# A change to a kernel

A Trainium2 kernel in Tile for eight cores. Each change is traced through the code before it is run; then its result is given, and at the end why.

## The inputs

From the reference program:

~~~python
kernel_name = 'mk_conv_attn_hybrid_d2_conv_nchw256_bb8e4e'
~~~

The reference program's inputs, by name, type and shape, before any split over the cores:

~~~text
x: bfloat16 [8, 256, 64, 64]
L0_conv_W_reduce: bfloat16 [64, 256]
L0_conv_W_proj: bfloat16 [256, 64]
L1_attn_W_qkv: bfloat16 [256, 384]
L1_attn_W_out: bfloat16 [128, 256]
L1_attn_b_out: bfloat16 [256]
L1_ffn_gate_w: bfloat16 [256, 8]
L1_ffn_gate_b: bfloat16 [8]
L1_ffn_w1: bfloat16 [8, 256, 1024]
L1_ffn_b1: bfloat16 [8, 1024]
L1_ffn_w2: bfloat16 [8, 1024, 256]
L1_ffn_b2: bfloat16 [8, 256]
~~~

## The kernel

This version passes the check below. Parts that the changes do not touch are left out, as marked.

~~~python
from contextlib import ExitStack
import numpy as np
import ml_dtypes
from concourse import mybir
import concourse.bass as bass
from concourse.bass_types import dram_disjoint_views
from concourse.libnrt import PhysicalAddress, get_dma_mask_from_physical, logical_to_physical_core_id
F32 = mybir.dt.float32
BF = mybir.dt.bfloat16
I32 = mybir.dt.int32
U32 = mybir.dt.uint32
ACT = mybir.ActivationFunctionType
ALU = mybir.AluOpType
AX = mybir.AxisListType.X
ET = mybir.EngineType
bf16 = ml_dtypes.bfloat16
SEGS = [(0, 4), (4, 8), (12, 8), (20, 8), (28, 4)]
NSEG = len(SEGS)
CH = 512
NSLOT = 1024 + CH
CAPT = 5120.0
def input_shard_spec():
    return {"x": (("core_a", "core_b", "hbm"), None, None, None)}
def _aug_tables():
    tok = np.arange(4096)
# ... lines 26 to 39 left out
    qa[24:40] = np.where(np.minimum(d, 16 - d) > 3, -128.0, 0.0)
    return ka.astype(bf16), qa.astype(bf16)
def _npad():
    rot = (np.arange(4096) + 64) % 4096
    y, x = rot // 64, rot % 64
    ny = np.minimum(y + 3, 63) - np.maximum(y - 3, 0) + 1
    nx = np.minimum(x + 3, 63) - np.maximum(x - 3, 0) + 1
    return (49 - ny * nx).astype(np.float32).reshape(32, 128).T.copy()
def kernel(tc, ins, outs):
    nc = tc.nc
    PE, V, S, G = nc.tensor, nc.vector, nc.scalar, nc.gpsimd
# ... lines 51 to 68 left out
    xd = [nc.dram_tensor(f"xd{s}", (128 * n, 256), BF) for s, (_, n) in enumerate(SEGS)]
    yd = [nc.dram_tensor(f"yd{s}", (128 * n, 256), BF) for s, (_, n) in enumerate(SEGS)]
    S.preload_act_table_set("natural_log_exp_and_others")
    with tc.sbuf_pool(name="const", bufs=1) as cp, tc.sbuf_pool(name="small", bufs=2) as sp:
        PS = {}
        def psf(shape, name):
            t = PS["p"].tile([128, 512], F32, name=name, tag="ps")
            return t
        def psb(name):
            t = PS["p"].tile([128, 1024], BF, name=name, tag="ps")
            return t
        cb = cp.tile([128, 384], BF, name="cb")
        cf = cp.tile([128, 256], F32, name="cf")
# ... lines 82 to 84 left out
        mk = cp.tile([128, 8], F32, name="mk")
        x1t = cp.tile([128, 32, 256], BF, name="x1t")
        w1s = cp.tile([128, 8, 2, 1024], BF, name="w1s")
        w2s = cp.tile([128, 8, 8, 256], BF, name="w2s")
        b1s = cp.tile([128, 64], F32, name="b1s")
        b2s = cp.tile([128, 16], F32, name="b2s")
        bo = cp.tile([128, 256], BF, name="bo")
        bog = cp.tile([128, 8], F32, name="bog")
        sumg = cp.tile([128, 8], F32, name="sumg")
        gb = cp.tile([128, 8], BF, name="gb")
        G1 = cp.tile([128, 32, 8], F32, name="G1")
        LG = cp.tile([128, 32, 8], F32, name="LG")
        oh = cp.tile([128, 32, 8], BF, name="oh")
        prb = cp.tile([128, 32], F32, name="prb")
        posn = cp.tile([128, 32], F32, name="posn")
        scl = cp.tile([128, 32], F32, name="scl")
        rstd1 = cp.tile([128, 32], F32, name="rstd1")
        mv2 = cp.tile([128, 32, 2], F32, name="mv2")
        rstd2 = cp.tile([128, 32], F32, name="rstd2")
        nmr = cp.tile([128, 32], F32, name="nmr")
        eps5 = cp.tile([128, 1], F32, name="eps5")
        V.memset(eps5[:], 1e-5)
        segc = cp.tile([128, NSEG, 8], F32, name="segc")
        slot = cp.tile([128, 32], U32, name="slot")
        ireg = cp.tile([1, NSEG, 20], I32, name="ireg")
        Mb = cp.tile([128, 2, 264], BF, name="Mb")
        with tc.sbuf_pool(name="xp", bufs=1) as xp:
            x1c = xp.tile([128, 2, 4096], BF, name="x1c")
            xn2 = None
            with tc.sbuf_pool(name="ab", bufs=1) as ap, tc.sbuf_pool(name="pt", bufs=9) as ptp, \
                    tc.sbuf_pool(name="w", bufs=2) as wp, tc.psum_pool(name="ps", bufs=8) as pp:
                PS["p"] = pp
                xe = ap.tile([128, 2, 4160], BF, name="xe")
                xh = [x[0, h * 128:(h + 1) * 128].rearrange("c h w -> c (h w)") for h in range(2)]
                wr = ap.tile([64, 256], BF, name="wr")
                wpj = ap.tile([128, 2, 64], BF, name="wpj")
                KA = ap.tile([105, 4096], BF, name="KA")
                QA = ap.tile([105, 4096], BF, name="QA")
                wqkv = ap.tile([128, 2, 384], BF, name="wqkv")
                wout = ap.tile([128, 264], BF, name="wout")
                gw = ap.tile([128, 2, 9], BF, name="gw")
                boc = ap.tile([128, 2], BF, name="boc")
                b1r = ap.tile([64, 128], BF, name="b1r")
                b2r = ap.tile([16, 128], BF, name="b2r")
# ... lines 129 to 149 left out
                wrT = ap.tile([128, 2, 64], BF, name="wrT")
# ... lines 151 to 154 left out
                Vt = ap.tile([128, 32, 65], BF, name="Vt")
                V.memset(Vt[:, :, 64:65], 1.0)
                em = ap.tile([128, 32], F32, name="em")
                pad = ap.tile([128, 32], F32, name="pad")
                G.memset(em[:], 0.0)
                crs = [ap.tile([128, 4, 128], BF, name=f"cr{i}") for i in range(2)]
                for i in range(2):
                    G.memset(crs[i][:], 0.0)
                PT = {}
                PTe = [ap.tile([128, 512], BF, name=f"pte{i}") for i in range(2)]
                kv = ap.tile([128, 32, 257], BF, name="kv")
                G.memset(kv[:, :, 256:257], 1.0)
                rmx = ap.tile([128, 4, 128], BF, name="rmx")
                FN = {}
                def feat(g):
# ... lines 170 to 178 left out
                    sq = wp.tile([128, 8, 64], F32, name="sq")
                    S.activation(out=sq[:], in_=t[:].rearrange("p (i r) -> p i r", i=8), func=ACT.Square)
                    ss = sp.tile([128, 8], F32, name="ss")
                    V.tensor_reduce(out=ss[:], in_=sq[:], axis=AX, op=ALU.add)
                    sc = sp.tile([128, 8], F32, name="sc")
# ... lines 184 to 186 left out
                    fn = ap.tile([128, 8, 65], BF, name=f"fn{g}")
                    mm = sp.tile([128, 8], F32, name="mm")
# ... lines 189 to 212 left out
                def s_chunk(i):
# ... lines 214 to 218 left out
                    p = PTe[i] if i < 2 else ptp.tile([128, 512], BF, name="pt")
# ... lines 220 to 229 left out
                def st_s(c):
                    for i in range(0 if c == 0 else 4 * c + 2, min(32, 4 * c + 6)):
                        s_chunk(i)
                def st_pv(c):
# ... lines 234 to 242 left out
                    den = sp.tile([128, 4], F32, name="den")
# ... lines 244 to 248 left out
                CT = {}
                XQ = {}
                def st_ct(c):
                    t = psb("crT")
                    for a in range(4):
                        PE.transpose(t[:, a * 128:(a + 1) * 128], crs[c % 2][:, a, :], ident)
                    corrT = wp.tile([128, 512], BF, name="corrT")
                    S.copy(corrT[:], t[:, 0:512])
                    CT[c] = corrT
                def st_x1(c):
# ... lines 259 to 267 left out
                    xq = wp.tile([128, 2, 512], BF, name="xsq")
                    G.tensor_tensor(out=xq[:], in0=x1c[:, :, cs], in1=x1c[:, :, cs], op=ALU.mult)
                    XQ[c] = xq
                def st_tm(c):
# ... lines 272 to 287 left out
                    mean = sp.tile([128, 4], F32, name="mean1")
                    var = sp.tile([128, 4], F32, name="var1")
# ... lines 290 to 315 left out
                wpT = ap.tile([128, 256], BF, name="wpT")
                wqT = ap.tile([128, 256], BF, name="wqT")
                wkv = ap.tile([128, 2, 256], BF, name="wkv")
                woT = ap.tile([128, 2, 128], BF, name="woT")
                bob = ap.tile([128, 2, 128], BF, name="bob")
                def prep1():
                    G.memset(wpT[64:128, :], 0.0)
                    t = psb("tw")
                    for h in range(2):
                        PE.transpose(t[0:64, h * 128:h * 128 + 128], wpj[:, h, :], ident)
                    V.tensor_copy(wpT[0:64, :], t[0:64, 0:256])
                def prep2():
# ... lines 328 to 335 left out
                    qm = sp.tile([128, 1], F32, name="qm")
# ... lines 337 to 397 left out
                mx = sp.tile([128, 1], F32, name="mx")
                V.tensor_reduce(out=mx[:], in_=t[:, 0:128], axis=AX, op=ALU.max)
                dg = ap.tile([128, 128], BF, name="dg")
# ... lines 401 to 403 left out
                mxb = ap.tile([128, 128], BF, name="mxb")
                V.tensor_copy(mxb[:], t[:, 0:128])
                cx = psf(None, "ctx")
                for c in range(8):
                    js = slice(4 * c, 4 * c + 4)
                    ek = ptp.tile([128, 4, 128], BF, name="pt")
# ... lines 410 to 414 left out
                rec = sp.tile([128, 1], F32, name="rec")
                V.reciprocal(out=rec[:], in_=cx[:, 128:129])
                V.tensor_scalar(out=rec[:], in0=rec[:], scalar1=float(32 ** -0.5), scalar2=None, op0=ALU.mult)
                Bm = ap.tile([128, 128], BF, name="Bm")
                V.scalar_tensor_tensor(out=Bm[:], in0=cx[:, 0:128], scalar=rec[:], in1=bmask, op0=ALU.mult, op1=ALU.mult)
                t = psf(None, "t2")
                PE.matmul(t[:, 0:256], Bm[:], wqT[:], start=True, stop=True)
                T2 = ap.tile([128, 256], BF, name="T2")
                V.tensor_copy(T2[:], t[:, 0:256])
                for h in range(2):
                    t = psf(None, "M")
                    PE.matmul(t[:, 0:264], T2[:, h * 128:(h + 1) * 128], wout[:], start=True, stop=True)
                    V.tensor_copy(Mb[:, h, :], t[:, 0:264])
            pin = tc.keep_in_program_order
            with tc.sbuf_pool(name="ff", bufs=1) as fp, tc.sbuf_pool(name="hp", bufs=2) as hp, \
                    tc.sbuf_pool(name="hmp", bufs=3) as hmp, \
                    tc.psum_pool(name="ps2", bufs=3) as pp2, tc.psum_pool(name="psh", bufs=3) as pph, \
                    tc.psum_pool(name="psy", bufs=2) as ppy:
                PS["p"] = pp2
                xTs = [fp.tile([128, 2, NSLOT], BF, name=f"xT{i}") for i in range(2)]
                yTs = [fp.tile([128, 2, NSLOT], BF, name=f"yT{i}") for i in range(2)]
                ys_ = [fp.tile([128, 2, CH], BF, name=f"ys{i}") for i in range(2)]
                def init_pads():
                    for i in range(2):
                        G.memset(ys_[i][:], 0.0)
                        G.memset(xTs[i][:, :, 512:NSLOT], 0.0)
                def b3(a, n):
                    return a.unsqueeze(1).to_broadcast([128, n, 8])
                def b8(a, n):
                    return a.unsqueeze(2).to_broadcast([128, n, 8])
                SM = {}
                def attn(s):
                    j0, TPS = SEGS[s]
                    n8 = TPS * 8
                    js = slice(j0, j0 + TPS)
                    s1 = sp.tile([128, 8], F32, name="s1")[:, 0:TPS]
                    s2 = sp.tile([128, 8], F32, name="s2")[:, 0:TPS]
                    g2 = psf(None, "g2")
                    for i in range(TPS):
                        j = j0 + i
                        xa = [x1c[:, h, 128 * j:128 * j + 128] for h in range(2)]
                        if i % 2 == 0:
                            t = psf(None, "A")
                        tt = t[:, (i % 2) * 256:(i % 2) * 256 + 256]
                        for h in range(2):
                            PE.matmul(tt, xa[h], Mb[:, h, 0:256], start=(h == 0), stop=(h == 1), skip_group_check=True)
                        for h in range(2):
                            PE.matmul(g2[:, i * 8:i * 8 + 8], xa[h], Mb[:, h, 256:264], start=(h == 0), stop=(h == 1), skip_group_check=True)
                        V.scalar_tensor_tensor(out=x1t[:, j, :], in0=tt, scalar=rstd1[:, j:j + 1],
                                               in1=x1t[:, j, :], op0=ALU.mult, op1=ALU.add, accum_out=s1[:, i:i + 1])
                        junk = hp.tile([128, 256], BF, name="junk")
                        S.activation(out=junk[:], in_=x1t[:, j, :], func=ACT.Square, accum_out=s2[:, i:i + 1])
                        yield
                    mean, rs = mv2[:, js, 0], rstd2[:, js]
                    V.tensor_scalar(out=mean, in0=s1[:], scalar1=1.0 / 256, scalar2=None, op0=ALU.mult)
                    msq = sp.tile([128, 8], F32, name="msq")[:, 0:TPS]
                    V.tensor_tensor(out=msq[:], in0=mean, in1=mean, op=ALU.mult)
                    yield
                    V.scalar_tensor_tensor(out=msq[:], in0=s2[:], scalar=1.0 / 256, in1=msq[:], op0=ALU.mult, op1=ALU.subtract)
                    yield
                    V.tensor_scalar(out=msq[:], in0=msq[:], scalar1=0.0, scalar2=None, op0=ALU.max)
                    yield
                    S.activation(out=rs, in_=msq[:], func=ACT.Ln, bias=eps5[:])
                    S.activation(out=rs, in_=rs, func=ACT.Exp, scale=-0.5)
                    V.scalar_tensor_tensor(out=nmr[:, js], in0=mean, scalar=-1.0, in1=rs, op0=ALU.mult, op1=ALU.mult)
                    yield
                    L = LG[:, js, :]
                    tmp = sp.tile([128, 8, 8], F32, name="tmp")[:, 0:TPS, :]
                    V.tensor_tensor(out=tmp[:], in0=g2[:, 0:n8].rearrange("p (a b) -> p a b", b=8), in1=b8(rstd1[:, js], TPS), op=ALU.mult)
                    yield
                    V.tensor_tensor(out=L, in0=G1[:, js, :], in1=tmp[:], op=ALU.add)
                    yield
                    V.tensor_tensor(out=tmp[:], in0=b8(mean, TPS), in1=b3(sumg[:], TPS), op=ALU.mult)
                    yield
                    V.tensor_tensor(out=L, in0=L, in1=tmp[:], op=ALU.subtract)
                    yield
                    V.tensor_tensor(out=L, in0=L, in1=b8(rs, TPS), op=ALU.mult)
                    yield
                    V.tensor_tensor(out=L, in0=L, in1=b3(gb[:], TPS), op=ALU.add)
                    yield
                    mxl = sp.tile([128, 8], F32, name="mxl")[:, 0:TPS]
                    mx8 = sp.tile([128, 8], F32, name="mx8")[:, 0:TPS]
                    V.tensor_reduce(out=mxl[:], in_=L, axis=AX, op=ALU.max)
                    yield
                    V.tensor_tensor(out=tmp[:], in0=L, in1=b8(mxl[:], TPS), op=ALU.is_equal)
                    yield
                    V.tensor_tensor(out=tmp[:], in0=tmp[:], in1=b3(emc, TPS), op=ALU.mult)
                    yield
                    V.tensor_reduce(out=mx8[:], in_=tmp[:], axis=AX, op=ALU.max)
                    yield
                    o = oh[:, js, :]
                    V.tensor_tensor(out=o, in0=b3(emc, TPS), in1=b8(mx8[:], TPS), op=ALU.is_equal)
                    yield
                    os_ = sp.tile([128, 8], BF, name="os")
                    osf = sp.tile([128, 8], F32, name="osf")
                    V.tensor_reduce(out=osf[:], in_=o.rearrange("p a b -> p b a"), axis=AX, op=ALU.add)
                    yield
                    V.tensor_copy(os_[:], osf[:])
                    yield
                    t = psf(None, "rk")
                    PE.matmul(t[:, 0:n8], tri, o, start=True, stop=False, skip_group_check=True)
                    for k in range(TPS - 1):
                        m = TPS - 1 - k
                        PE.matmul(t[:, (k + 1) * 8:n8], ones, oh[:, j0 + k, :].unsqueeze(1).to_broadcast([128, m, 8]),
                                  start=False, stop=(k == TPS - 2), skip_group_check=True)
                    t2 = psf(None, "ct")
                    PE.matmul(t2[:, 0:8], ones, os_[:], start=True, stop=True, skip_group_check=True)
                    PE.matmul(t2[:, 9:16], ones, os_[:, 0:1].to_broadcast([128, 7]), start=True, stop=False, skip_group_check=True)
                    for e in range(1, 7):
                        PE.matmul(t2[:, 9 + e:16], ones, os_[:, e:e + 1].to_broadcast([128, 7 - e]),
                                  start=False, stop=(e == 6), skip_group_check=True)
                    st8 = sp.tile([128, 8], F32, name="st8")
                    V.memset(st8[:, 0:1], 0.0)
                    yield
                    V.tensor_copy(st8[:, 1:8], t2[:, 9:16])
                    yield
                    V.tensor_copy(segc[:, s, :], t2[:, 0:8])
                    yield
                    rk = sp.tile([128, 8, 8], F32, name="rk")[:, 0:TPS, :]
                    V.tensor_tensor(out=rk[:], in0=t[:, 0:n8].rearrange("p (a b) -> p a b", b=8), in1=o, op=ALU.mult)
                    yield
                    V.tensor_reduce(out=posn[:, js], in_=rk[:], axis=AX, op=ALU.add)
                    yield
                    V.tensor_tensor(out=rk[:], in0=o, in1=b3(st8[:], TPS), op=ALU.mult)
                    yield
                    sl = sp.tile([128, 8], F32, name="sl")[:, 0:TPS]
                    V.tensor_reduce(out=sl[:], in_=rk[:], axis=AX, op=ALU.add)
                    yield
                    V.tensor_tensor(out=slot[:, js], in0=sl[:], in1=posn[:, js], op=ALU.add)
                    yield
                    scat = []
                    xn2 = hp.tile([128, 8, 256], BF, name="xn2")
                    for i in range(TPS):
                        j = j0 + i
                        if i % 2:
                            S.activation(out=xn2[:, i, :], in_=x1t[:, j, :], func=ACT.Identity, scale=rstd2[:, j:j + 1], bias=nmr[:, j:j + 1])
                        else:
                            V.tensor_scalar(out=xn2[:, i, :], in0=x1t[:, j, :], scalar1=rstd2[:, j:j + 1], scalar2=nmr[:, j:j + 1], op0=ALU.mult, op1=ALU.add)
                        sc_ = nc.gpsimd.indirect_dma_start(
                            out=xd[s][:, :], out_offset=bass.IndirectOffsetOnAxis(ap=slot[:, j:j + 1], axis=0),
                            in_=xn2[:, i, :], in_offset=None)
                        for p_ in scat:
                            tc.declare_no_dep(sc_.ins, p_.ins, reason="slots are distinct")
                        scat.append(sc_)
                        yield
                    x_ = hp.tile([128, 8, 256], BF, name="xs")
                    ld_ = nc.sync.dma_start(out=x_[:, 0:TPS], in_=xd[s][:, :].rearrange("(i p) d -> p i d", p=128))
                    for p_ in scat:
                        tc.add_manual_dep(ld_.ins, p_.ins.name, mybir.DependencyInfo(
                            mybir.DependencyClass.Sync, mybir.DependencyReason.DATA), reason="all slots written")
                    SM[s] = x_
                    DUMP = TPS * 128
                    cn = segc[0:1, s, :]
                    has = sp.tile([1, 8], F32, name="has")
                    q1 = sp.tile([1, 8], F32, name="q1")
                    V.tensor_scalar(out=has[:], in0=cn, scalar1=0.5, scalar2=None, op0=ALU.is_gt)
                    yield
                    V.tensor_scalar(out=ireg[:, s, 9:17], in0=cn, scalar1=1.0, scalar2=float(CH), op0=ALU.max, op1=ALU.min)
                    yield
                    V.scalar_tensor_tensor(out=q1[:], in0=st8[0:1, :], scalar=float(-DUMP), in1=has[:], op0=ALU.add, op1=ALU.mult)
                    yield
                    V.tensor_scalar(out=ireg[:, s, 0:8], in0=q1[:], scalar1=float(DUMP), scalar2=None, op0=ALU.add)
                    yield
                    if TPS > 4:
                        r3 = sp.tile([1, 3], F32, name="r3")
                        V.tensor_scalar(out=q1[:], in0=cn, scalar1=float(-CH), scalar2=0.0, op0=ALU.add, op1=ALU.max)
                        V.tensor_reduce(out=r3[:, 0:1], in_=q1[:], axis=AX, op=ALU.add)
                        V.tensor_scalar(out=has[:], in0=q1[:], scalar1=0.5, scalar2=None, op0=ALU.is_gt)
                        V.scalar_tensor_tensor(out=q1[:], in0=st8[0:1, :], scalar=float(CH - DUMP), in1=has[:], op0=ALU.add, op1=ALU.mult)
                        V.tensor_reduce(out=r3[:, 1:2], in_=q1[:], axis=AX, op=ALU.add)
                        V.scalar_tensor_tensor(out=q1[:], in0=emc[0:1, :], scalar=-8.0, in1=has[:], op0=ALU.add, op1=ALU.mult)
                        V.tensor_reduce(out=r3[:, 2:3], in_=q1[:], axis=AX, op=ALU.add)
                        V.tensor_scalar(out=ireg[:, s, 17:18], in0=r3[:, 0:1], scalar1=1.0, scalar2=None, op0=ALU.max)
                        V.tensor_scalar(out=ireg[:, s, 8:9], in0=r3[:, 1:2], scalar1=float(DUMP), scalar2=None, op0=ALU.add)
                        V.tensor_scalar(out=ireg[:, s, 18:19], in0=r3[:, 2:3], scalar1=-1.0, scalar2=None, op0=ALU.mult)
                    V.tensor_tensor(out=tmp[:], in0=L, in1=b8(mxl[:], TPS), op=ALU.subtract)
                    yield
                    S.activation(out=tmp[:], in_=tmp[:], func=ACT.Exp)
                    V.tensor_reduce(out=prb[:, js], in_=tmp[:], axis=AX, op=ALU.add)
                    yield
                    V.reciprocal(out=prb[:, js], in_=prb[:, js])
                def load(s):
                    x_, xT = SM[s], xTs[s % 2]
                    TPS = SEGS[s][1]
                    for i in range(0, TPS, 4):
                        t = psb("xTp")
                        t4 = t[:].rearrange("p (h i k) -> p h i k", h=2, i=4)
                        for k in range(4):
                            for h in range(2):
                                pin(PE.transpose(t4[:, h, k, :], x_[:, i + k, h * 128:(h + 1) * 128], ident))
                        o = xT[:, :, i * 128:(i + 4) * 128]
                        ii = t[:].rearrange("p (h i) -> p h i", h=2)
                        if (i // 4) % 2:
                            S.copy(o, ii)
                        else:
                            V.tensor_copy(o, ii)
                        yield
                psr = [PE.shape_register(i) for i in range(4)]
                vsr = [V.shape_register(i) for i in range(4)]
                ssr = [S.shape_register(i) for i in range(4)]
                wr_ = {k: e.alloc_register(f"wreg{k}") for k, e in (("p", PE), ("v", V), ("s", S))}
                IT = {}
                def item_begin(n, s, e):
                    xT = xTs[s % 2]
                    i = n % 4
                    dump = SEGS[s][1] * 128
                    st = nc.values_load(ireg[0:1, s, e:e + 1], engines=[ET.DVE], min_val=0, max_val=dump)
                    for kk, eng, sr in (("p", PE, psr), ("v", V, vsr), ("s", S, ssr)):
                        eng.reg_load(wr_[kk], ireg[0:1, s, 9 + e:10 + e])
                        eng.move_shape([sr[i]], [[(1, wr_[kk])]])
                    xq = hp.tile([128, 2, CH], BF, name="xq")
                    V.tensor_copy(xq[:], xT[:, :, bass.ds(st, CH)])
                    hm = hmp.tile([128, 8, CH], BF, name="hm")
                    if e < 8:
                        bi1, bi2, we = b1s[:, e * 8:e * 8 + 8], b2s[:, e * 2:e * 2 + 2], slice(e, e + 1)
                    else:
                        ev_ = nc.values_load(ireg[0:1, s, 18:19], engines=[ET.DVE], min_val=0, max_val=7)
                        ep = nc.values_load(ireg[0:1, s, 18:19], engines=[ET.PE], min_val=0, max_val=7)
                        bx = sp.tile([128, 10], F32, name="bx")
                        V.tensor_copy(bx[:, 0:8], b1s[:, bass.ds(ev_ * 8, 8)])
                        V.tensor_copy(bx[:, 8:10], b2s[:, bass.ds(ev_ * 2, 2)])
                        bi1, bi2, we = bx[:, 0:8], bx[:, 8:10], bass.ds(ep, 1)
                    IT[n] = dict(s=s, e=e, st=st, xq=xq, hm=hm, b1=bi1, b2=bi2, we=we, a=psr[i], b=vsr[i], c=ssr[i])
                def item_l1(n, f):
                    d = IT[n]
                    t = pph.tile([128, 512], F32, name="H", tag="ps")
                    for h in range(2):
                        PE.matmul(t[:].shape_from_register(d["a"]),
                                  w1s[:, d["we"], h, f * 128:(f + 1) * 128].rearrange("p o c -> p (o c)"),
                                  d["xq"][:, h, :].shape_from_register(d["a"]), start=(h == 0), stop=(h == 1))
                    bi = d["b1"][:, f:f + 1]
                    if f % 2 or f == 4:
                        S.activation(out=d["hm"][:, f, :].shape_from_register(d["c"]), in_=t[:].shape_from_register(d["c"]), func=ACT.Relu, bias=bi)
                    else:
                        V.tensor_scalar(out=d["hm"][:, f, :].shape_from_register(d["b"]), in0=t[:].shape_from_register(d["b"]),
                                        scalar1=bi, scalar2=0.0, op0=ALU.add, op1=ALU.max)
                def item_l2(n, f):
                    d = IT[n]
                    if f == 0:
                        d["Y"] = [ppy.tile([128, 512], F32, name=f"Y{k}", tag="ps") for k in range(2)]
                    for k in range(2):
                        PE.matmul(d["Y"][k][:].shape_from_register(d["a"]),
                                  w2s[:, d["we"], f, k * 128:(k + 1) * 128].rearrange("p o c -> p (o c)"),
                                  d["hm"][:, f, :].shape_from_register(d["a"]), start=(f == 0), stop=(f == 7))
                    if f == 7:
                        yq = ys_[n % 2]
                        t = d["Y"]
                        V.tensor_scalar(out=yq[:, 1, :].shape_from_register(d["b"]), in0=t[1][:].shape_from_register(d["b"]),
                                        scalar1=d["b2"][:, 1:2], scalar2=None, op0=ALU.add)
                        S.activation(out=yq[:, 0, :].shape_from_register(d["c"]), in_=t[0][:].shape_from_register(d["c"]), func=ACT.Identity, bias=d["b2"][:, 0:1])
                        V.tensor_copy(yTs[d["s"] % 2][:, :, bass.ds(d["st"], CH)], yq[:])
                def ydump(s):
                    yT = yTs[s % 2]
                    TPS = SEGS[s][1]
                    ys = hp.tile([128, 8, 256], BF, name="yr")
                    for i in range(0, TPS, 4):
                        t = psb("yTp")
                        t4 = t[:].rearrange("p (k d) -> p k d", k=4)
                        for k in range(4):
                            for h in range(2):
                                PE.transpose(t4[:, k, h * 128:(h + 1) * 128], yT[:, h, (i + k) * 128:(i + k + 1) * 128], ident)
                        if (i // 4) % 2:
                            S.copy(ys[:, i:i + 4, :], t4)
                        else:
                            V.tensor_copy(ys[:, i:i + 4, :], t4)
                        yield
                    nc.sync.dma_start(out=yd[s][:, :].rearrange("(i p) d -> p i d", p=128), in_=ys[:, 0:TPS])
                YG = {}
                def gather(s, c):
                    yg = hp.tile([128, 4, 256], BF, name="yg")
                    for a in range(4):
                        j = SEGS[s][0] + 4 * c + a
                        nc.gpsimd.indirect_dma_start(
                            out=yg[:, a, :], out_offset=None, in_=yd[s][:, :],
                            in_offset=bass.IndirectOffsetOnAxis(ap=slot[:, j:j + 1], axis=0))
                    YG[s, c] = yg
                    yield
                def combine(s, c):
                    yg = YG[s, c]
                    q = SEGS[s][0] // 4 + c
                    oc = hp.tile([128, 1024], BF, name="oc")
                    t = psb("oTp")
                    t4 = t[:].rearrange("p (h k c) -> p h k c", h=2, k=4)
                    for a in range(4):
                        j = 4 * q + a
                        pin(V.scalar_tensor_tensor(out=yg[:, a, :], in0=yg[:, a, :], scalar=scl[:, j:j + 1],
                                                   in1=x1t[:, j, :], op0=ALU.mult, op1=ALU.add))
                        for h in range(2):
                            pin(PE.transpose(t4[:, h, a, :], yg[:, a, h * 128:(h + 1) * 128], ident))
                        yield
                    S.copy(oc[:], t[:])
                    ship(q, oc)
                    yield
                def out_cols(q, o, i):
                    if q < 7:
                        return [(o[..., 64 + 512 * q:576 + 512 * q], i)]
                    return [(o[..., 3648:4096], i[..., 0:448]), (o[..., 0:64], i[..., 448:512])]
                def recv(q, total):
                    cc.wait_inc(sems[q], total, acquire=[xi[q][:, :, :]])
                    for h in range(2):
                        o = out[1:8, h * 128:(h + 1) * 128].rearrange("r c h w -> r c (h w)")
                        for oo, ii in out_cols(q, o, xi[q][:, :, h * 512:(h + 1) * 512]):
                            nc.sync.dma_start(out=oo, in_=ii)
                def ship(q, oc):
                    for arm in tc.SwitchCoreId([ET.Pool, ET.SP]):
                        r = arm.logical % 8
                        node = arm.node_id_4
                        phys = [logical_to_physical_core_id(arm.logical - r + k, node) for k in range(8)]
                        if r == 0:
                            total = sum(bin(get_dma_mask_from_physical(p, phys[0])).count("1") for p in phys[1:])
                            if oc is not None:
                                for h in range(2):
                                    o = out[0, h * 128:(h + 1) * 128].rearrange("c h w -> c (h w)")
                                    for oo, ii in out_cols(q, o, oc[:, h * 512:(h + 1) * 512]):
                                        nc.sync.dma_start(out=oo, in_=ii)
                            if q > 0:
                                recv(q - 1, total)
                        elif oc is not None:
                            dst = PhysicalAddress.from_phys(phys[0], node_id=node)
                            cc.remote_dma(xi[q][r - 1], oc[:], remote_sem=sems[q], pid=dst.pnc, routing_id=dst.rid,
                                          dma_engine_mask=get_dma_mask_from_physical(phys[r], phys[0]))
                def cap_send():
                    tot = sp.tile([128, 8], F32, name="tot")
                    V.tensor_copy(tot[:], segc[:, 0, :])
                    for s in range(1, NSEG):
                        V.tensor_tensor(out=tot[:], in0=tot[:], in1=segc[:, s, :], op=ALU.add)
                    inc = cc.remote_dma_broadcast_einops(ev[:], tot[:], remote_sem=sems[8], repeat="R p f -> S p R f")
                    cc.wait_inc(sems[8], inc, acquire=[ev[:]])
                    yield
                def cap_apply():
                    t = psf(None, "cnt")
                    PE.matmul(t[:, 0:8], ones[64:128, :], oh[64:128, 31, :], start=True, stop=True)
                    r0 = sp.tile([128, 8], F32, name="r0")
                    V.tensor_copy(r0[:], t[:, 0:8])
                    me = sp.tile([128, 8, 8], F32, name="me")
                    V.tensor_tensor(out=me[:], in0=ev[:], in1=mk[:].unsqueeze(2).to_broadcast([128, 8, 8]), op=ALU.mult)
                    for d in (4, 2, 1):
                        V.tensor_tensor(out=me[:, 0:d, :], in0=me[:, 0:d, :], in1=me[:, d:2 * d, :], op=ALU.add)
                    kp = sp.tile([128, 32], F32, name="kp")
                    run = sp.tile([128, 8], F32, name="run")
                    V.tensor_tensor(out=run[:], in0=me[:, 0, :], in1=r0[:], op=ALU.add)
                    for s in range(NSEG):
                        j0, TPS = SEGS[s]
                        js = slice(j0, j0 + TPS)
                        tmp = sp.tile([128, 8, 8], F32, name="tmp")[:, 0:TPS, :]
                        V.tensor_tensor(out=tmp[:], in0=oh[:, js, :], in1=b3(run[:], TPS), op=ALU.mult)
                        if s == NSEG - 1:
                            adj = sp.tile([128, 8], F32, name="adj")
                            V.tensor_tensor(out=adj[64:128, :], in0=me[64:128, 0, :], in1=segc[64:128, s, :], op=ALU.subtract)
                            V.tensor_tensor(out=adj[64:128, :], in0=adj[64:128, :], in1=r0[64:128, :], op=ALU.add)
                            V.tensor_tensor(out=tmp[64:128, TPS - 1, :], in0=oh[64:128, 31, :], in1=adj[64:128, :], op=ALU.mult)
                        yield
                        V.tensor_reduce(out=kp[:, js], in_=tmp[:], axis=AX, op=ALU.add)
                        V.tensor_tensor(out=run[:], in0=run[:], in1=segc[:, s, :], op=ALU.add)
                    V.tensor_tensor(out=kp[:], in0=kp[:], in1=posn[:], op=ALU.add)
                    V.tensor_scalar(out=kp[:], in0=kp[:], scalar1=CAPT - 0.5, scalar2=None, op0=ALU.is_lt)
                    V.tensor_tensor(out=scl[:], in0=kp[:], in1=prb[:], op=ALU.mult)
                ev = cp.tile([128, 8, 8], F32, name="evc")
                xi = [nc.dram_tensor(f"xi{q}", (7, 128, 1024), BF) for q in range(8)]
                stack = ExitStack()
                cc = stack.enter_context(tc.collective(
                    replica_groups=[list(range(8))], shared_outs=[ev[:]] + [t[:, :, :] for t in xi], sems=9))
                sems = cc.sems
                def run(g):
                    for _ in g:
                        pass
                run(attn(0))
                init_pads()
                run(attn(1))
                run(load(0))
                items = [(s, e) for s in range(NSEG) for e in range(8 + (SEGS[s][1] > 4))]
                first = {}
                for n, (s, e) in enumerate(items):
                    first.setdefault(s, n)
                LAG = 2
                st_of = lambda s, e: (first[s] + e - 1) * 8
                bg = [(0, attn(2)), (36, load(1)), (44, attn(3))]
                bg += [(st_of(1, 1) + LAG + 4, ydump(0)), (0, gather(0, 0)), (0, attn(4)), (0, load(2)), (0, cap_send())]
                bg += [(st_of(1, 7), cap_apply()), (st_of(1, 7), combine(0, 0))]
                for s in (1, 2, 3):
                    bg += [(st_of(s + 1, 1) + LAG + 4, ydump(s)), (0, gather(s, 0)), (0, gather(s, 1))]
                    if s < 3:
                        bg += [(st_of(s + 1, 4), load(s + 2))]
                    bg += [(st_of(s + 1, 5), combine(s, 0)), (st_of(s + 1, 7), combine(s, 1))]
                def step(now, force=None):
                    while bg:
                        t0, g = bg[0]
                        if t0 > now and force is None:
                            return
                        try:
                            next(g)
                            if force is None:
                                return
                        except StopIteration:
                            bg.pop(0)
                            if g is force:
                                return
                need = {}
                for t0, g in bg:
                    if g.__name__ == "load":
                        need[len(need) + 1] = g
                item_begin(0, *items[0])
                for f in range(8):
                    item_l1(0, f)
                total = len(items) * 8
                for k in range(total + LAG):
                    i1 = k + 8
                    if i1 < total:
                        n, f = divmod(i1, 8)
                        if f == 0:
                            s, e = items[n]
                            if e == 0 and any(g is need[s] for _, g in bg):
                                step(k, need[s])
                            item_begin(n, s, e)
                        item_l1(n, f)
                    i2 = k - LAG
                    if i2 >= 0:
                        item_l2(*divmod(i2, 8))
                    step(k)
                while bg:
                    step(10 ** 9)
                run(ydump(NSEG - 1))
                run(gather(NSEG - 1, 0))
                run(combine(NSEG - 1, 0))
                ship(8, None)
                stack.close()
~~~

## The check

Each version is built for the chip and then run in the instruction-level simulator with its race detector on. The run must end, and the outputs must be finite and agree with the reference within bounds. A version can fail by a data race, a semaphore race, a deadlock, NaN or inf, wrong values, a read of memory that it has not written, or a refusal by the build. The simulator fills memory that was never written with NaN and refuses most reads of bytes that still belong to an earlier tile. Tile gives a tile its slot at its first write; tiles of one tag take their slots in the order in which the code first writes them, while other ready work may be reordered; a deadlock over slots is found when the kernel is built.

## Change 1, to the kernel above

~~~diff
--- before.py
+++ after.py
@@ -471,37 +471,30 @@
                     V.tensor_tensor(out=msq[:], in0=mean, in1=mean, op=ALU.mult)
                     yield
                     V.scalar_tensor_tensor(out=msq[:], in0=s2[:], scalar=1.0 / 256, in1=msq[:], op0=ALU.mult, op1=ALU.subtract)
-                    yield
                     V.tensor_scalar(out=msq[:], in0=msq[:], scalar1=0.0, scalar2=None, op0=ALU.max)
                     yield
                     S.activation(out=rs, in_=msq[:], func=ACT.Ln, bias=eps5[:])
                     S.activation(out=rs, in_=rs, func=ACT.Exp, scale=-0.5)
                     V.scalar_tensor_tensor(out=nmr[:, js], in0=mean, scalar=-1.0, in1=rs, op0=ALU.mult, op1=ALU.mult)
-                    yield
                     L = LG[:, js, :]
                     tmp = sp.tile([128, 8, 8], F32, name="tmp")[:, 0:TPS, :]
                     V.tensor_tensor(out=tmp[:], in0=g2[:, 0:n8].rearrange("p (a b) -> p a b", b=8), in1=b8(rstd1[:, js], TPS), op=ALU.mult)
                     yield
                     V.tensor_tensor(out=L, in0=G1[:, js, :], in1=tmp[:], op=ALU.add)
-                    yield
                     V.tensor_tensor(out=tmp[:], in0=b8(mean, TPS), in1=b3(sumg[:], TPS), op=ALU.mult)
                     yield
                     V.tensor_tensor(out=L, in0=L, in1=tmp[:], op=ALU.subtract)
-                    yield
                     V.tensor_tensor(out=L, in0=L, in1=b8(rs, TPS), op=ALU.mult)
                     yield
                     V.tensor_tensor(out=L, in0=L, in1=b3(gb[:], TPS), op=ALU.add)
-                    yield
                     mxl = sp.tile([128, 8], F32, name="mxl")[:, 0:TPS]
                     mx8 = sp.tile([128, 8], F32, name="mx8")[:, 0:TPS]
                     V.tensor_reduce(out=mxl[:], in_=L, axis=AX, op=ALU.max)
                     yield
                     V.tensor_tensor(out=tmp[:], in0=L, in1=b8(mxl[:], TPS), op=ALU.is_equal)
-                    yield
                     V.tensor_tensor(out=tmp[:], in0=tmp[:], in1=b3(emc, TPS), op=ALU.mult)
                     yield
                     V.tensor_reduce(out=mx8[:], in_=tmp[:], axis=AX, op=ALU.max)
-                    yield
                     o = oh[:, js, :]
                     V.tensor_tensor(out=o, in0=b3(emc, TPS), in1=b8(mx8[:], TPS), op=ALU.is_equal)
                     yield
@@ -510,7 +503,6 @@
                     V.tensor_reduce(out=osf[:], in_=o.rearrange("p a b -> p b a"), axis=AX, op=ALU.add)
                     yield
                     V.tensor_copy(os_[:], osf[:])
-                    yield
                     t = psf(None, "rk")
                     PE.matmul(t[:, 0:n8], tri, o, start=True, stop=False, skip_group_check=True)
                     for k in range(TPS - 1):
@@ -527,16 +519,13 @@
                     V.memset(st8[:, 0:1], 0.0)
                     yield
                     V.tensor_copy(st8[:, 1:8], t2[:, 9:16])
-                    yield
                     V.tensor_copy(segc[:, s, :], t2[:, 0:8])
                     yield
                     rk = sp.tile([128, 8, 8], F32, name="rk")[:, 0:TPS, :]
                     V.tensor_tensor(out=rk[:], in0=t[:, 0:n8].rearrange("p (a b) -> p a b", b=8), in1=o, op=ALU.mult)
-                    yield
                     V.tensor_reduce(out=posn[:, js], in_=rk[:], axis=AX, op=ALU.add)
                     yield
                     V.tensor_tensor(out=rk[:], in0=o, in1=b3(st8[:], TPS), op=ALU.mult)
-                    yield
                     sl = sp.tile([128, 8], F32, name="sl")[:, 0:TPS]
                     V.tensor_reduce(out=sl[:], in_=rk[:], axis=AX, op=ALU.add)
                     yield
@@ -568,11 +557,9 @@
                     has = sp.tile([1, 8], F32, name="has")
                     q1 = sp.tile([1, 8], F32, name="q1")
                     V.tensor_scalar(out=has[:], in0=cn, scalar1=0.5, scalar2=None, op0=ALU.is_gt)
-                    yield
                     V.tensor_scalar(out=ireg[:, s, 9:17], in0=cn, scalar1=1.0, scalar2=float(CH), op0=ALU.max, op1=ALU.min)
                     yield
                     V.scalar_tensor_tensor(out=q1[:], in0=st8[0:1, :], scalar=float(-DUMP), in1=has[:], op0=ALU.add, op1=ALU.mult)
-                    yield
                     V.tensor_scalar(out=ireg[:, s, 0:8], in0=q1[:], scalar1=float(DUMP), scalar2=None, op0=ALU.add)
                     yield
                     if TPS > 4:
@@ -715,20 +702,20 @@
                         o = out[1:8, h * 128:(h + 1) * 128].rearrange("r c h w -> r c (h w)")
                         for oo, ii in out_cols(q, o, xi[q][:, :, h * 512:(h + 1) * 512]):
                             nc.sync.dma_start(out=oo, in_=ii)
-                def ship(q, oc):
+                def ship(q, oc, got=None):
                     for arm in tc.SwitchCoreId([ET.Pool, ET.SP]):
                         r = arm.logical % 8
                         node = arm.node_id_4
                         phys = [logical_to_physical_core_id(arm.logical - r + k, node) for k in range(8)]
                         if r == 0:
                             total = sum(bin(get_dma_mask_from_physical(p, phys[0])).count("1") for p in phys[1:])
+                            if got is not None:
+                                recv(got, total)
                             if oc is not None:
                                 for h in range(2):
                                     o = out[0, h * 128:(h + 1) * 128].rearrange("c h w -> c (h w)")
                                     for oo, ii in out_cols(q, o, oc[:, h * 512:(h + 1) * 512]):
                                         nc.sync.dma_start(out=oo, in_=ii)
-                            if q > 0:
-                                recv(q - 1, total)
                         elif oc is not None:
                             dst = PhysicalAddress.from_phys(phys[0], node_id=node)
                             cc.remote_dma(xi[q][r - 1], oc[:], remote_sem=sems[q], pid=dst.pnc, routing_id=dst.rid,
@@ -788,29 +775,43 @@
                     first.setdefault(s, n)
                 LAG = 2
                 st_of = lambda s, e: (first[s] + e - 1) * 8
-                bg = [(0, attn(2)), (36, load(1)), (44, attn(3))]
-                bg += [(st_of(1, 1) + LAG + 4, ydump(0)), (0, gather(0, 0)), (0, attn(4)), (0, load(2)), (0, cap_send())]
-                bg += [(st_of(1, 7), cap_apply()), (st_of(1, 7), combine(0, 0))]
-                for s in (1, 2, 3):
-                    bg += [(st_of(s + 1, 1) + LAG + 4, ydump(s)), (0, gather(s, 0)), (0, gather(s, 1))]
-                    if s < 3:
-                        bg += [(st_of(s + 1, 4), load(s + 2))]
-                    bg += [(st_of(s + 1, 5), combine(s, 0)), (st_of(s + 1, 7), combine(s, 1))]
+                def land(q):
+                    ship(None, None, q)
+                    yield
+                lane_a = [(0, attn(2)), (st_of(1, 1), attn(3)), (0, attn(4)), (0, cap_send())]
+                lane_b = [(36, load(1))]
+                for s in range(NSEG - 1):
+                    lane_b += [(st_of(s + 1, 1) + LAG + 4, ydump(s)), (0, gather(s, 0))]
+                    if s == 1:
+                        lane_b += [(st_of(2, 3), cap_apply()), (0, combine(0, 0))]
+                    if SEGS[s][1] > 4:
+                        lane_b.append((0, gather(s, 1)))
+                    if s + 2 < NSEG:
+                        lane_b.append((st_of(s + 1, 4), load(s + 2)))
+                    if s > 0:
+                        q = SEGS[s][0] // 4
+                        lane_b += [(st_of(s + 1, 5), combine(s, 0)), (0, land(q - 1)), (st_of(s + 1, 7), combine(s, 1))]
+                        if s < NSEG - 2:
+                            lane_b.append((0, land(q)))
+                lanes = [lane_a, lane_b]
                 def step(now, force=None):
-                    while bg:
-                        t0, g = bg[0]
-                        if t0 > now and force is None:
-                            return
-                        try:
-                            next(g)
-                            if force is None:
-                                return
-                        except StopIteration:
-                            bg.pop(0)
-                            if g is force:
-                                return
+                    for bg in lanes:
+                        while bg:
+                            t0, g = bg[0]
+                            if t0 > now and force is None:
+                                break
+                            if force is not None and not any(g_ is force for _, g_ in bg):
+                                break
+                            try:
+                                next(g)
+                                if force is None:
+                                    break
+                            except StopIteration:
+                                bg.pop(0)
+                                if g is force:
+                                    break
                 need = {}
-                for t0, g in bg:
+                for t0, g in lane_b:
                     if g.__name__ == "load":
                         need[len(need) + 1] = g
                 item_begin(0, *items[0])
@@ -823,7 +824,7 @@
                         n, f = divmod(i1, 8)
                         if f == 0:
                             s, e = items[n]
-                            if e == 0 and any(g is need[s] for _, g in bg):
+                            if e == 0 and any(g is need[s] for _, g in lane_b):
                                 step(k, need[s])
                             item_begin(n, s, e)
                         item_l1(n, f)
@@ -831,10 +832,11 @@
                     if i2 >= 0:
                         item_l2(*divmod(i2, 8))
                     step(k)
-                while bg:
+                while any(lanes):
                     step(10 ** 9)
                 run(ydump(NSEG - 1))
+                ship(None, None, 6)
                 run(gather(NSEG - 1, 0))
                 run(combine(NSEG - 1, 0))
-                ship(8, None)
+                ship(None, None, 7)
                 stack.close()
~~~

### Trace

1. Diff, in order.
   - `attn` loses twelve or so `yield`s; its instructions and their order stay. Tags: PSUM `ps` (3 slots), `sp` and `hp` (2 each).
   - `ship` gains `got`; `recv(q - 1, total)` is replaced by `recv(got, total)`, placed before core 0's own stores. Touches `sems[q]`, `xi[q]`, `out[1:8]`.
   - `bg` becomes `lane_a` (attention, `cap_send`) and `lane_b` (`load`, `ydump`, `gather`, `cap_apply`, `combine`, `land`); new generator `land`.
   - `step` advances both lanes; `need` and the force test look at `lane_b`.
   - The tail calls `ship(None, None, 6)` and `ship(None, None, 7)` in place of `ship(8, None)`.

2. Item numbering. Segments of 4, 8, 8, 8, 4 blocks give 8, 9, 9, 9, 8 items, so `first` is 0, 8, 17, 26, 35 and the total is 43*8 = 344 steps. `st_of(1,1)` = 64, `st_of(1,4)` = 88, `st_of(2,1)` = 136, `st_of(2,3)` = 152, `st_of(2,4)` = 160.

3. Lane A schedule. With TPS 8, `attn` now yields 8 times in its first loop, 14 times up to `slot`, 8 in the scatter loop, then 4: 34 in all. `attn(2)` runs in k = 0..33. `attn(3)` starts at 64 and ends at 98, where `attn(4)` begins in the same call (26 yields, 98..123). `cap_send` starts at 124 and is exhausted at 125.

4. Does `cap_apply` read `ev`, `segc`, `posn` or `prb` before the code that writes them? It is due at 152 in lane B, and lane A is empty from 125. A forced drain could bring it forward, yet forcing happens only for a missing load: at k = 56, 128, 200 and 272. `load(1)` is due at 36 and `load(2)` at 88, and both are exhausted long before 56 and 128. The writes therefore precede the reads in program order, and Tile tracks them.

5. Lane B from there: `ydump(0)` at 70, `gather(0,0)` at 71, `load(2)` at 88, `ydump(1)` at 142, `gather(1,0)`, `cap_apply` 152..156, `combine(0,0)` from 157, `gather(1,1)`, `load(3)` about 163, well before item 26 begins at k = 200. `load(4)` is due at `st_of(3,4)` = 232, before 272. In `need`, keys 1..4 meet `load(1)`..`load(4)` in order, so each `xTs` buffer is filled before its items.

6. Can interleaving exhaust the three PSUM slots of `ps`? The overlap is `attn(3)` with `ydump(0)` at k = 70 and `load(2)` at 88. At 70 the attention lane is at its i = 6, holding `g2` and one `A`; `yTp` is the third tile, written and copied out within one step. The next `A` is needed only by the following attention loop, and its predecessors were read earlier in program order. At 88 attention is past `rk` and `ct`. `combine`, which holds `oTp` over several steps, starts after lane A is empty. No cycle appears.

7. Two-slot tags in `hp`. `xs` of segment 3 is loaded near k = 94, after `load(1)` finished; that of segment 4 near 120, after `load(2)` at 90. For `yg`, `gather(0,0)` and `gather(1,0)` fill both slots, and `gather(1,1)` is placed after `combine(0,0)`, so its slot's release stands earlier in the code. Later pairs are consumed before the next pair is gathered. `tmp` in `cap_apply` follows every `attn`.

8. Buffers shared across segments. The last `item_l2` of segment 0 is at k = 63 + 2 = 65 and `ydump(0)` comes at 70; for segment 1, 137 against 142. `load(3)` overwrites `xTs[1]` at 163, and the last segment-1 item copies from it at k = 120. Those orders hold.

9. Removed `yield`s carry no synchronisation: they only choose where other lanes' instructions are interposed in program order. Same-engine dependencies such as `msq` written then read still get Tile's semaphores, so the Trainium skill's warning that VectorE's DRAIN does not protect a read after write is met.

10. Is each chunk q received exactly once? The old text called `recv(q - 1)` from `ship(q)` for q = 1..8, hence 0..7. The shipped chunks are unchanged: `combine(s, c)` uses `SEGS[s][0] // 4 + c`, giving 0; 1, 2; 3, 4; 5, 6; 7. Receives now:
   - s = 1, q = 1: `land(0)`, then `s < NSEG - 2` is 1 < 3, so `land(1)`.
   - s = 2, q = 3: `land(2)`, then 2 < 3, so `land(3)`.
   - s = 3, q = 5: `land(4)`; then 3 < 3 is false, so no `land(5)`.
   - Tail: `ship(None, None, 6)` and `ship(None, None, 7)`.
   The set is 0, 1, 2, 3, 4, 6, 7. Chunk 5 is absent.

11. Does another line store chunk 5? `combine` calls `ship(q, oc)` with `got` left at None, so no receive happens there. The `r == 0` arm with `oc` stores only `out[0, ...]`. The seven other cores write `xi[5]` and raise `sems[5]`, but the copy `nc.sync.dma_start(out=oo, in_=ii)` into `out[1:8]` exists solely in `recv`. For q = 5 `out_cols` names columns 64 + 2560 = 2624 up to 3136, for both channel halves. These 512 columns of images 1..7 on core 0 are never written by the printed code, and no other chunk's range covers them: q = 4 ends at 2624 and q = 6 starts at 3136.

12. Do the other receives hang? `land(q-1)` follows the sending of q - 1 by every core in the same program order; the senders' arms wait for none of core 0's receives. `ship(None, None, 6)` likewise follows `combine(3,1)`. The waits can be met. For `sems[5]` there is an increment with no wait at all; the printed lines do not show whether `stack.close()` objects to that.

13. Weighing: build, slots and tracked dependencies come out clean, while the omitted `recv(5)` is certain on every schedule. Unwritten memory is filled with NaN, so the run is expected to end with NaN in 512 columns of seven images, failing the finiteness test. A complaint about the unconsumed semaphore or remote write is the lesser alternative, wrong finite values if the output starts cleared another.

Verdict before the run: it produces NaN or inf (chance of passing: 3 in 100).

### Result

The version failed with a semaphore race.

~~~text
concourse.bass_interp.WorkerRaceCondition: Worker process crashed during simulation: 1 (exit code 1)
Worker 1 raised bass_rust.SemaphoreRace: Pool (I-52706) clears semaphore 106:collective_5_88 from 80 to 0 but is not ordered after these increments of it, which may then land after it:
core 3 (I-9432) (incremented it to 16)
core 5 (I-9427) (incremented it to 24)
core 1 (I-9430) (incremented it to 40)
core 6 (I-9424) (incremented it to 48)
core 7 (I-9425) (incremented it to 56)
core 4 (I-9426) (incremented it to 64)
core 2 (I-9431) (incremented it to 80)
~~~

## Trying a fix

Steps 10 to 12 found it: chunk 5 has no receive. Likely `collective_5_88` is `sems[5]`, semaphore 106. The seven senders, cores 1 to 7, bring it to 80, and Pool clears it unordered. `if s < NSEG - 2` drops `land(5)`; the tail starts at 6. Receiving it after `combine(3, 1)` suffices.

~~~diff
--- before.py
+++ after.py
@@ -792,6 +792,5 @@
                         q = SEGS[s][0] // 4
                         lane_b += [(st_of(s + 1, 5), combine(s, 0)), (0, land(q - 1)), (st_of(s + 1, 7), combine(s, 1))]
-                        if s < NSEG - 2:
-                            lane_b.append((0, land(q)))
+                        lane_b.append((0, land(q)))
                 lanes = [lane_a, lane_b]
                 def step(now, force=None):
~~~

For s = 3 the lane now adds `land(5)`, so the receives are 0 to 5 from the lane and 6 and 7 from the tail, each once. The announced total on `sems[5]` orders the clear after all increments, and `out[1:8]` gains columns 2624 to 3136. The new step stands after every core's send of chunk 5 and holds no tile. The remaining risk is a second fault in the lane interleaving that this race hid; steps 4 to 8 make it small. Chance of passing: 92 in 100.

The patched version passed the check.

The run confirms that `land(5)` clears the semaphore race and that no second fault in the lanes or the tail shows in the check; the patched version was not run on a chip. The patch cures the fault: it announces the count and also adds the missing copy of `xi[5]`. Its wait holds accesses of `xi[5]` and the kernel's end, so both lanes and the early receives stay. No other chunk lacks a receive.

## Why change 1 failed

The rule comes from the message: a clear must be ordered after every earlier increment of the semaphore. On the chunks' semaphores the kernel's end waits only for announced counts, and only `cc.wait_inc(sems[q], total, ...)` in `recv` announces those of the chunks. Before the change, `ship(q, ...)` called `recv(q - 1, total)` for every q from 1 to 8, which gave each sent chunk its announcement.

On a chip the harm is plain from the code: core 0 never copies `xi[5]` into columns 2624 to 3135 of `out[1:8]`, so the output is wrong there whatever the semaphore does (not run). For the race by itself, only the checker is shown to object; a late increment spoiling a later use is likely possible but not shown.

The trace in hindsight. Step 10 found the cause, and step 11 followed it to the unwritten output. Step 12 added a true remark: "For `sems[5]` there is an increment with no wait at all; the printed lines do not show whether `stack.close()` objects to that." The wrong turn is in step 13, which ranked it as "the lesser alternative" and put NaN in the output first. It was assumed that the run would reach the comparison of outputs.

The printed text gave reason to rank it higher. The check lists a semaphore race among the ways to fail. Seven remote sends without a `wait_inc` are a candidate for it, and such a race is met during simulation, before outputs are compared.

Step 12's "The waits can be met", said of the other receives, is right, but `wait_inc` as used here itself stalls no core: it declares a count, which the kernel's end waits for, and holds core 0's later accesses of `xi[q]`.

To carry over. When receives are moved from a fixed place into a conditional schedule, list the chunks sent and the chunks received and compare them. A chunk sent without its `wait_inc` leaves increments that, unless something else does so, nothing orders before the semaphore's clear, and here that race was reported ahead of the missing data.
